# A change to a kernel

A Trainium2 kernel in raw Bass. Each change is traced through the code before it is run; then its result is given, and at the end why.

## The inputs

From the reference program:

~~~python
kernel_name = 'mk_gnn_resnorm_d1_gnn_r8_b0dc7f'
_drawn_inputs = setup_inputs
def setup_inputs(seed: int=0):
    np.random.seed(seed)
    _w = jnp.asarray
    def _rec_inputs():
        import jax
        import jax.numpy as jnp
        _gk = jax.random.key(seed)
        x = -0.000202 + 1 * jax.random.normal(jax.random.fold_in(_gk, 1), (12500, 64), jnp.float32)
        src = jax.random.randint(jax.random.fold_in(_gk, 2), (200000,), 0, 12500, jnp.int32)
        dst = jax.random.randint(jax.random.fold_in(_gk, 3), (200000,), 0, 12500, jnp.int32)
        _o = jnp.argsort(dst, stable=True)
        src = src[_o]
        dst = dst[_o]
        return (x, src, dst)
    x, src, dst = _rec_inputs()
    def _L0_gnn_setup():
        import jax, jax.numpy as jnp
        import numpy as np
        N_NODES = 12500
        N_EDGES = 150000
        HID = 64
        N_LAYERS = 3
        GAMMA = -0.45
        ZETA = 1.05
        key = jax.random.key(seed)
        ks = jax.random.split(key, 8)
        s = 0.05
        return {'features': jax.random.normal(ks[0], (N_NODES, HID), jnp.float32), 'nb_W': jax.random.normal(ks[1], (N_LAYERS, HID, HID), jnp.float32) * s, 'nb_b': jnp.zeros((N_LAYERS, HID), jnp.float32), 'self_W': jax.random.normal(ks[2], (N_LAYERS, HID, HID), jnp.float32) * s, 'self_b': jnp.zeros((N_LAYERS, HID), jnp.float32), 'att1_W': jax.random.normal(ks[3], (N_LAYERS, 2 * HID, HID), jnp.float32) * s, 'att1_b': jnp.zeros((N_LAYERS, HID), jnp.float32), 'att2_W': jax.random.normal(ks[4], (N_LAYERS, HID, 1), jnp.float32) * s, 'att2_b': jnp.zeros((N_LAYERS, 1), jnp.float32), 'row': jax.random.randint(ks[5], (N_EDGES,), 0, N_NODES, jnp.int32), 'col': jax.random.randint(ks[6], (N_EDGES,), 0, N_NODES, jnp.int32)}
    _L0_gnn_all = _L0_gnn_setup()
    _L0_gnn_in = {k: v for k, v in _L0_gnn_all.items() if k in ('nb_W', 'nb_b', 'self_W', 'self_b', 'att1_W', 'att1_b', 'att2_W', 'att2_b')}
    del _L0_gnn_all
    return {'x': x, 'src': src, 'dst': dst, 'L0_gnn_nb_W': _L0_gnn_in['nb_W'], 'L0_gnn_nb_b': _L0_gnn_in['nb_b'], 'L0_gnn_self_W': _L0_gnn_in['self_W'], 'L0_gnn_self_b': _L0_gnn_in['self_b'], 'L0_gnn_att1_W': _L0_gnn_in['att1_W'], 'L0_gnn_att1_b': _L0_gnn_in['att1_b'], 'L0_gnn_att2_W': _L0_gnn_in['att2_W'], 'L0_gnn_att2_b': _L0_gnn_in['att2_b']}
def setup_inputs(seed=0):
    import zlib
    import numpy as np
    out = dict(_drawn_inputs(seed))
    spreads = {'L0_gnn_nb_b': (0.0, 0.8),
     'L0_gnn_self_b': (0.0, 0.8),
     'L0_gnn_att1_b': (0.0, 0.8),
     'L0_gnn_att2_b': (0.0, 0.8)}
    factors = {'L0_gnn_nb_W': 8.0, 'L0_gnn_self_W': 8.0, 'L0_gnn_att1_W': 8.0, 'L0_gnn_att2_W': 8.0}
    for name, (base, spread) in spreads.items():
        noise = np.random.default_rng([zlib.crc32(name.encode()), seed]).standard_normal(out[name].shape)
        drawn = base * np.exp(spread * noise) if base else spread * noise
        out[name] = jnp.asarray(drawn.astype(out[name].dtype))
    for name, factor in factors.items():
        out[name] = (out[name] * factor).astype(out[name].dtype)
    return out
~~~

## The kernel

This version passes the check below. Parts that the changes do not touch are left out, as marked.

~~~python
import math
import struct
from contextlib import ExitStack
import concourse.bass as bass
from concourse import mybir
F32 = mybir.dt.float32
BF16 = mybir.dt.bfloat16
I32 = mybir.dt.int32
ALU = mybir.AluOpType
ACT = mybir.ActivationFunctionType
AX = mybir.AxisListType
ds = bass.ds
GAMMA, ZETA = -0.45, 1.05
PARTS = 128
def ceil_div(a, b):
    return -(-a // b)
class Steps:
    def __init__(self, sem, base=0):
        self.sem, self.base, self.n = sem, base, 0
    def mark(self, instruction):
        self.n += 1
        return instruction.then_inc(self.sem, 1)
    def wait(self, engine):
        engine.wait_ge(self.sem, self.base + self.n)
def build(nc, x, src, dst, nb_W, nb_b, self_W, self_b, att1_W, att1_b, att2_W, att2_b, out):
    NODES, HID = x.shape
    EDGES = src.shape[0]
    LAYERS = nb_W.shape[0]
    U = 8
    GRP = 4
    BLOCKS = ceil_div(NODES, PARTS)
    NODE_STEPS = ceil_div(BLOCKS, 2 * GRP)
    NB = NODE_STEPS * 2 * GRP
# ... lines 34 to 53 left out
    HIST_STEPS = ceil_div(BLOCKS, 2)
# ... lines 55 to 66 left out
    with ctx:
        def sb(name, shape, dt):
            return ctx.enter_context(nc.sbuf_tensor(name, shape, dt))
        def sem(name):
            return ctx.enter_context(nc.semaphore(name))
        def two(name):
            return [sem(f"{name}{h}") for h in range(2)]
        def four(name):
            return [sem(f"{name}{h}") for h in range(4)]
        qx_table = nc.dram_tensor("qx_table", (TABLE, 2 * HID), F32, kind="Internal").ap()
# ... lines 77 to 79 left out
        qx_rows = qx_table.rearrange("(p b) d -> p b d", p=PARTS)
# ... lines 81 to 86 left out
        ident_f = sb("ident_f", [PARTS, PARTS], F32)
# ... lines 88 to 93 left out
        x_cur = sb("x_cur", [PARTS, NB, HID], F32)
        total = sb("total", [PARTS, NB, HID], F32)
        acc = sb("acc", [PARTS, NB + U, HID], F32)
        p_all = sb("p_all", [PARTS, NB, HID], F32)
        p3 = p_all[:, :, :].rearrange("p b d -> p (b d)").bitcast(BF16)
        d_node = sb("d_node", [PARTS, NB], F32)
        d3 = sb("d3", [PARTS, 3, NB], BF16)
        rows_sum = sb("rows_sum", [PARTS, NB], F32)
        stat = sb("stat", [PARTS, 4, NB], F32)
# ... lines 103 to 115 left out
        acc_flat = acc[:, :, :].rearrange("p b d -> p (b d)")
        lane_row, lane_lo, lane_hi = (acc_flat[:, k * (TILES + AHEAD):(k + 1) * (TILES + AHEAD)].bitcast(I32)
                                      for k in range(3))
        keys = [acc_flat[:, h * COLS:(h + 1) * COLS] for h in range(2)]
        hits = [acc_flat[:, 2 * COLS + h * EW // 2:2 * COLS + (h + 1) * EW // 2].bitcast(BF16)[:, 0:ECOLS] for h in range(2)]
        down = acc_flat[:, 2 * COLS + EW:2 * COLS + EW + PARTS]
# ... lines 122 to 136 stand in the diff
        def ring(name, shape, dt):
            return [sb(f"{name}{h}", shape, dt) for h in range(2)]
        onehots = sb("onehots", [PARTS, 4 * U, PARTS], BF16)
        hot_a, hot_b = ([onehots[:, h * U:(h + 1) * U, :] for h in (first, first + 1)] for first in (0, 2))
        onehot_t = ring("onehot_t", [PARTS, U, PARTS], F32)
# ... lines 142 to 145 left out
        hidden = ring("hidden", [PARTS, U, HID], F32)
        small = ring("small", [PARTS, 8, U], F32)
        mask3 = ring("mask3", [PARTS, U, 3], BF16)
        rows_now = ring("rows_now", [PARTS, U], F32)
        rows_a, rows_b = rows_now, ring("rows_b", [PARTS, U], F32)
        g_hot = sb("g_hot", [PARTS, U, PARTS], F32)
        k_weight = ring("k_weight", [PARTS, 2, U], F32)
# ... lines 153 to 160 left out
        k_hot = [sb("k_hot0", [PARTS, U, PARTS], F32), in_p3([U, PARTS], F32),
                 spare[:, 0:U * PARTS].rearrange("p (k m) -> p k m", m=PARTS)]
        g_x = spare[:, U * PARTS:U * PARTS + U * HID].rearrange("p (k d) -> p k d", d=HID)
        got = ring("got", [PARTS, U, 2 * HID], F32) + [g_hot, k_hot[0]]
        k_cols = [in_p3([U, PARTS], BF16) for _ in range(3)]
# ... lines 166 to 175 stand in the diff
        bank = [ctx.enter_context(nc.psum_tensor(f"bank{i}", [PARTS, 512], F32)) for i in range(8)]
        bank_t = bank[0][:, :].bitcast(BF16).rearrange("p (k m) -> p k m", k=U)
        bank_p = [bank[2 + h][:, :].rearrange("p (k d) -> p k d", k=U) for h in range(2)]
        bank_r = bank[6]
        bank_d = [bank[4 + c][:, :].rearrange("p (k m) -> p k m", k=U // 2) for c in range(3)]
        s_rows, s_load = sem("s_rows"), sem("s_load")
        pool_go, pe_go, dve_go, sp_go = sem("pool_go"), sem("pe_go"), sem("dve_go"), sem("sp_go")
        s_iota, s_const, s_open = sem("s_iota"), sem("s_const"), sem("s_open")
        s_chain, s_hits, s_hitsum = sem("s_chain"), two("s_hits"), two("s_hitsum")
        s_hist, s_tiles, s_need = sem("s_hist"), sem("s_tiles"), sem("s_need")
        s_stage, s_turn, s_even, s_odd, s_lo, s_edges = (
# ... lines 187 to 195 stand in the diff
            sem("a_hot"), sem("a_tr"), sem("a_trc"), sem("a_p"),
            sem("a_sum"), sem("a_sig"), sem("a_m3"), sem("a_row"))
        a_ch, a_rows, a_hotb = sem("a_ch"), sem("a_rows"), sem("a_hotb")
        m_rows, m_ch, m_sqrt, m_d, m_y, m_yst = (
            sem("m_rows"), sem("m_ch"), sem("m_sqrt"), sem("m_d"), sem("m_y"), sem("m_yst"))
        g_idx, g_got, g_w, g_o, g_acc = two("g_idx"), two("g_got"), sem("g_w"), sem("g_o"), sem("g_acc")
        k_colin, k_xin, k_o = ([sem(f"{name}{c}") for c in range(3)] for name in ("k_colin", "k_xin", "k_o"))
        k_away = sem("k_away")
        k_onehot = [sem("k_onehot_dve"), sem("k_onehot_act")]
        k_rows, k_sel, k_wt, k_w, k_xs, g_xs, k_acc = (
            sem("k_rows"), sem("k_sel"), sem("k_wt"), sem("k_w"), sem("k_xs"), sem("g_xs"),
            [sem(f"k_acc{c}") for c in range(3)])
        l_end = sem("l_end")
        f_ch, f_mid, f_sq, f_var, f_sqrt, f_out, f_done = (
            sem("f_ch"), sem("f_mid"), sem("f_sq"), sem("f_var"), sem("f_sqrt"), sem("f_out"), sem("f_done"))
# ... lines 211 to 216 stand in the diff
            return l * (QUADS + (i % 3 == 2)) + (quad + (i // 3 + 1 + (i % 3 == 2)))
        def summed(l, quad, i):
            return k_o[i % 3], nth(l, quad, i)
# ... lines 220 to 227 left out
        def turned_out(n, q):
            return bank[q][:, :].rearrange("p (c m) -> p c m", m=PARTS)
# ... lines 230 to 235 left out
        def _(sp):
            def load(to, of):
                loads[0] += 16
                sp.dma_start(to, of).then_inc(s_load, 16)
            sp.wait_ge(s_open, 1)
            for to, of, signal in ((row_in, src, s_rows), (col_in, dst, s_load)):
                sp.dma_start(to[:, 0:EC], of[0:EC * PARTS].rearrange("(p c) -> p c", c=EC)).then_inc(signal, 16)
                if EREST:
                    sp.dma_start(to[0:EREST, EC:EC + 1],
                                 of[EC * PARTS:EDGES].rearrange("(p c) -> p c", c=1)).then_inc(signal, 16)
            loads[0] += ROW_LOADS
# ... lines 247 to 274 stand in the diff
                        sp.sem_inc(sp_go, 1)
                        sp.dma_start(kept_x[ds((b * 3 + j) * PARTS, PARTS), :].rearrange("p (k d) -> p k d", k=U),
                                     got[j][:, :, HID:2 * HID]).then_inc(a_kept[j], 16)
                sp.wait_ge(m_y, l + 1)
                sp.dma_start(y_table.rearrange("(p b) d -> p b d", p=PARTS), x_cur[:, :, :]).then_inc(m_yst, 16)
                for j in range(3):
                    sp.wait_ge(a_kept[j], (l + 1) * (16 * QUADS))
                    sp.sem_inc(sp_go, 1)
                def load_columns(c, at):
                    sp.dma_start(k_cols[c], col_rows[ds(at, U), :].rearrange("t e -> (t e)")
                                 .partition_broadcast(PARTS).rearrange("p (t e) -> p t e", e=PARTS)).then_inc(k_colin[c], 16)
                sp.wait_ge(t_table, 16)
                for i in range(2):
                    load_columns(i, i * U)
                sp.sem_inc(sp_go, 1)
                with sp.Fori(0, B_BODIES) as b:
                    for i in range(6):
                        sp.wait_ge(k_sel, l * (2 * (K_STEPS + 1)) + (b * 6 + i) * 2)
                        sp.sem_inc(sp_go, 1)
                        load_columns((i + 2) % 3, look_step(b, i + 2) * U)
                        sp.wait_ge(*summed(l, b * 2, i - 3))
                        sp.sem_inc(sp_go, 1)
                        sp.dma_start(k_x[i % 3][:, :, :], kept_x[ds((b * 6 + i) * PARTS, PARTS), :]
                                     .rearrange("p (k d) -> p k d", k=U)).then_inc(k_xin[i % 3], 16)
            done = 0
            for c in range(PIECES):
                first, end = piece(c).start, min(piece(c).stop, FULL)
                sp.wait_ge(f_out, c + 1)
                if first < end:
                    sp.dma_start(out[first * PARTS:end * PARTS, :].rearrange("(b p) d -> p b d", p=PARTS),
                                 total[:, first:end, :]).then_inc(f_done, 16)
                    done += 16
                if LAST and piece(c).start <= FULL < piece(c).stop:
                    sp.dma_start(out[FULL * PARTS:NODES, :], total[0:LAST, FULL, :]).then_inc(f_done, 16)
                    done += 16
            sp.wait_ge(f_done, done)
        @block.gpsimd
        def _(pool):
# ... lines 313 to 330 stand in the diff
                        pool.wait_ge(a_idx[j], l * (QUADS + (j < 3)) + (b + 1))
                        pool.sem_inc(pool_go, 1)
                        for k in range(U):
                            pool.indirect_dma_start(
                                got[j][:, k, :], None, qx_table,
# ... lines 336 to 340 left out
                pool.sem_inc(pool_go, 1)
                with pool.Fori(0, B_BODIES) as b:
                    for j in range(2):
                        pool.wait_ge(g_idx[j], l * (B_BODIES + 1) + b + 1)
                        pool.sem_inc(pool_go, 1)
                        for k in range(U):
                            pool.indirect_dma_start(
                                got[j][:, k, 0:HID], None, y_table,
# ... lines 349 to 351 left out
        def _(pe):
            mm = nc.tensor.matmul
            turn = nc.tensor.transpose
            def plus(to, lhsT, rhs):
                return mm(to, lhsT, rhs, start=False, stop=True, skip_group_check=True)
            pe.wait_ge(s_const, 1)
            mm(bank[5][:, :], zeros_b[:, 0:PARTS], zeros_b[:, :], start=True, stop=True, skip_group_check=True)
            with pe.Fori(0, HIST_STEPS) as b:
                for h in range(2):
                    pe.wait_ge(s_hits[h], b + 1)
                    for at in range(0, ECOLS, 512):
                        w = min(512, ECOLS - at)
                        last = plus(bank[5][:, 0:w], band[:, ds(b * 2 + (PARTS - 2 * HIST_STEPS + h), PARTS)],
                                    hits[h][:, at:at + w])
                    last.then_inc(s_hitsum[h], 1)
            plus(bank[5][:, 0:8], zeros_b[:, 0:PARTS], zeros_b[:, 0:8]).then_inc(s_hist, 1)
            pe.wait_ge(s_tiles, 1)
            mm(bank[7][:, 0:PARTS], cnt_w[:, :], ident_f[:, :], start=True, stop=True).then_inc(s_need, 1)
            for n in range(TURNS):
                pe.wait_ge(s_stage, marks_before(n))
                of = keys[stages_before(n) % 2]
                for c in range(COLS // PARTS):
                    last = turn(bank[c // 4][:, (c % 4) * PARTS:(c % 4 + 1) * PARTS],
                                of[:, c * PARTS:(c + 1) * PARTS], ident_f[:, :])
                    if c % 4 == 3:
# ... lines 377 to 404 stand in the diff
                    pe.wait_ge(a_hot, l * (GROUPS + 2) + (g + 1))
                    pe.wait_ge(a_trc, l * (GROUPS + 2) + g)
                    for k in range(U):
                        last = turn(bank_t[:, k, :], hot_a[j][:, k, :], ident_b[:, :])
                    last.then_inc(a_tr, 1)
                def row_terms(h, g, *read):
                    pe.load(blk[h], block_of[0:1, ds(g * U, U)])
# ... lines 412 to 414 left out
                    for k in range(U):
                        last = mm(bank_p[h][:, k, :], onehot_t[h][:, k, :],
                                  p_all[:, ds(ids[k], 1), :].rearrange("p o d -> p (o d)"), start=True, stop=True)
                    last.then_inc(a_p, 1)
# ... lines 419 to 421 left out
                with pe.Fori(0, GROUPS // 2) as b:
                    for j in range(2):
# ... lines 424 to 429 left out
                        for k in range(U):
                            last = plus(bank_r[:, ds(at[k] * 4, 3)], hot_b[j][:, k, :], mask3[j][:, k, :])
                        last.then_inc(a_row, 1)
                plus(bank_r[:, 0:4], zeros_b[:, 0:PARTS], zeros_b[:, 0:4]).then_inc(m_rows, 1)
                def pick_rows(b, i):
                    k = b * 3 + i
                    pe.wait_ge(*turned(l, b, i))
                    for q in range(2):
                        n = 2 * i + q
                        if not isinstance(k, int) or n >= 3:
                            pe.wait_ge(k_sel, l * (2 * (K_STEPS + 1)) + b * 6 + (n - 2))
                        for e in range(U // 2):
                            for s in range(3):
                                last = mm(bank_d[n % 3][:, e, 0:NB], look_t[i % 3][:, q * (U // 2) + e, :],
                                          d3[:, s, :], start=(s == 0), stop=(s == 2))
                        last.then_inc(k_rows, 1)
# ... lines 446 to 452 left out
                def sum_edges(to, j, hot, rows, ready, half):
                    of = pe.snap(spot[j], min_val=0, max_val=(1 << 3 * U) - 1)
                    to_left = HID.bit_length() - 1
                    for k in range(U):
                        bits = of >> (3 * k - to_left) if 3 * k > to_left else of << (to_left - 3 * k) if 3 * k < to_left else of
                        at = pe.snap(bits & ((U - 1) * HID), min_val=0, max_val=(U - 1) * HID)
                        if k % (U // 2) == 0:
                            pe.wait_ge(ready, half + (k // (U // 2) + 1))
                        last = plus(to[:, ds(at, HID)], hot[:, k, :], rows[:, k, 0:HID])
                    return last
# ... lines 463 to 465 left out
                clear(bank[2]).then_inc(k_o[2], 1)
                spots(0)
                with pe.Fori(0, QUADS) as b:
                    m = l * QUADS + b
                    for i in range(3):
                        k = b * 3 + i
                        pe.wait_ge(*joined(l, b, i - 3))
                        clear(bank[i])
                        pe.wait_ge(k_w, l * (K_STEPS + 1) + k + 1)
                        sum_edges(bank[i], i, k_hot[i], k_x[i], k_xs, (l * K_STEPS + k) * 2).then_inc(k_o[i], 1)
# ... lines 476 to 478 left out
                        if i == 1:
                            pe.wait_ge(g_acc, m)
                            clear(bank[3])
                            pe.wait_ge(g_w, m + 1)
                            sum_edges(bank[3], 3, g_hot, g_x, g_xs, m * 2).then_inc(g_o, 1)
                        stay_busy(2)
                pe.sem_inc(pe_go, 1)
        @block.scalar
        def _(act):
            a = nc.scalar
            for n in range(TURNS):
                for q in (0, 2):
                    act.wait_ge(s_turn, 4 * n + q + 1)
# ... lines 492 to 506 stand in the diff
                    a.copy(index[j][:, :], col_id[:, j * U:(j + 1) * U]).then_inc(a_idx[j], 1)
                def keep_turned(h, g, picked_up):
                    act.wait_ge(a_tr, l * (GROUPS + 2) + (g + 1))
                    act.wait_ge(a_p, l * (GROUPS + 1) + picked_up)
                    a.copy(onehot_t[h][:, :, :], bank_t).then_inc(a_trc, 1)
                keep_turned(0, 0, 0)
                keep_turned(1, 1, 0)
                with act.Fori(0, QUADS) as b:
                    for j in range(4):
# ... lines 516 to 523 left out
                        a.copy(index[to][:, :], col_id[:, ds((g + 3) * U, U)]).then_inc(a_idx[to], 1)
                act.wait_ge(m_ch, l * 7 + 2)
                a.activation(stat[:, 0, :], rows_sum[:, :], ACT.Sqrt).then_inc(m_sqrt, 1)
                for j in range(2):
                    act.wait_ge(a_idx[j], (l + 1) * (QUADS + 1))
                    a.copy(index[j][:, :], col_id[:, (4 * j + 3) * U:(4 * j + 4) * U]).then_inc(g_idx[j], 1)
                def scale_rows(to, rows, by, signal):
                    for k in range(U):
                        last = a.activation(to[:, k, 0:HID], rows[:, k, 0:HID], ACT.Copy, scale=by(k))
                        if k % (U // 2) == U // 2 - 1:
                            last.then_inc(signal, 1)
                def look_onehot(b, i):
                    c, k = i % 3, b * 6 + i
                    sem, n = turned(l, b * 2, i)
                    act.wait_ge(*columns_in(l, b, i))
                    act.wait_ge(sem, n - 1)
                    a.activation(k_far, k_cols[c], ACT.Abs, bias=minus_part[:, :]).then_inc(k_away, 1)
                    if not isinstance(k, int):
                        act.wait_ge(k_rows, l * (2 * (K_STEPS + 2)) + (k - 2) * 2)
                    act.wait_ge(k_away, n)
                    a.activation(look_t[c], k_far, ACT.Relu, bias=one[:, :], scale=-1.0).then_inc(sem, 1)
                look_onehot(0, 1)
                with act.Fori(0, B_BODIES) as b:
                    for i in range(6):
# ... lines 548 to 557 left out
                        scale_rows(g_x, got[j], lambda k: mask[:, ds((b * 8 + (4 * j + 3)) * U + k, 1)], g_xs)
                        a.copy(index[j][:, :], col_id[:, ds((b * 8 + (4 * j + 11)) * U, U)]).then_inc(g_idx[j], 1)
            for c in range(PIECES):
                some = piece(c)
                act.wait_ge(f_mid, c + 1)
                a.activation(acc[:, some, :], total[:, some, :], ACT.Square).then_inc(f_sq, 1)
                act.wait_ge(f_var, c + 1)
                a.activation(stat[:, 2, some], stat[:, 1, some], ACT.Sqrt, bias=eps[:, :],
                             scale=1.0 / HID).then_inc(f_sqrt, 1)
        @block.vector
        def _(dve):
            v = nc.vector
            c = Steps(s_chain)
            shift = PARTS.bit_length() - 1
            def link(instruction, steps=None):
                (steps or c).mark(instruction)
                (steps or c).wait(dve)
# ... lines 575 to 581 stand in the diff
            v.memset(one[:, :], 1.0)
            v.memset(band[:, 0:PARTS - 1], 0.0)
            v.memset(band[:, PARTS - 1:PARTS], 1.0)
            v.memset(band[:, PARTS:2 * PARTS], 0.0)
# ... lines 586 to 590 left out
            v.tensor_scalar(minus_part[:, :], part_f[:, :], -1.0, None, ALU.mult)
            v.tensor_scalar(down, iota_f[:, :], -1.0, float(PARTS - 1), ALU.mult, ALU.add)
            v.tensor_scalar(ident_b[:, :], iota_f[:, :], part_f[:, :], None, ALU.is_equal)
            v.tensor_scalar(ident_f[:, :], iota_f[:, :], part_f[:, :], None, ALU.is_equal)
# ... lines 595 to 597 left out
            v.tensor_scalar(odd[:, 0:1], odd_i[:, :], -2.0, 1.0, ALU.mult, ALU.add)
            v.tensor_scalar(odd[:, 1:2], odd_i[:, :], 2.0, -1.0, ALU.mult, ALU.add).then_inc(s_const, 1)
# ... lines 600 to 603 left out
            with dve.Fori(0, HIST_STEPS) as b:
                for h in range(2):
                    dve.wait_ge(s_hitsum[h], b)
                    v.tensor_scalar(hits[h], bucket, down[:, ds(b * 2 + (PARTS - 2 * HIST_STEPS + h), 1)], None,
# ... lines 608 to 615 left out
            link(v.tensor_reduce(cnt[:, 0:1], bank[5][:, :], AX.X, ALU.add))
            link(v.tensor_scalar(cnt_i[:, 0:1], cnt[:, 0:1], float(PARTS - 1), None, ALU.add))
# ... lines 618 to 621 left out
            v.tensor_copy(cnt_w[:, :], cnt[:, 3:4].to_broadcast([PARTS, PARTS])).then_inc(s_tiles, 1)
# ... lines 623 to 632 left out
            def stage(n, bit):
                of, to = (keys[(n + h) % 2].rearrange("p (n two m) -> p n two m", two=2, m=1 << bit) for h in range(2))
# ... lines 635 to 638 left out
            def take_turned(n):
                for q in (1, 3):
                    dve.wait_ge(s_turn, 4 * n + q + 1)
                    last = v.tensor_copy(turned_to(n, q), turned_out(n, q)).then_inc(s_odd, 1)
# ... lines 643 to 646 left out
            for k in range(1, COL_BITS + 1):
# ... lines 648 to 652 left out
                elif k < COL_BITS:
                    half = keys[n % 2].rearrange("p (h m) -> p h m", h=2)
                    for h in range(2):
                        g.mark(v.tensor_scalar(half[:, h, :], half[:, h, :], odd[:, h:h + 1], None, ALU.mult))
# ... lines 657 to 667 left out
                for bit in reversed(range(COL_BITS)):
                    stage(n, bit)
                    n += 1
# ... lines 671 to 677 stand in the diff
            v.tensor_scalar(lane_row, lane_keys, ROW_AT, 2 * PARTS - 1, ALU.logical_shift_right, ALU.bitwise_and)
            v.tensor_scalar(lane_lo, lane_keys, PARTS - 1, None, ALU.bitwise_and)
            link(v.tensor_scalar(lane_hi, lane_keys, shift, PARTS - 1, ALU.logical_shift_right, ALU.bitwise_and))
            v.tensor_copy(row_lo[:, :], lane_row)
            v.tensor_copy(col_hi[:, :], lane_hi)
            link(v.scalar_tensor_tensor(out=col_id[:, :], in0=lane_lo, scalar=float(NB), in1=lane_hi,
                                        op0=ALU.mult, op1=ALU.add))
# ... lines 685 to 690 left out
            link(v.tensor_tensor(spots, by_step, by_step[:, :, 0:1].to_broadcast(steps_wide), ALU.subtract))
            v.memset(spots_of[0:1, GROUPS:GROUPS + 4], 0)
            packed = spots_of[0:1, 0:GROUPS].unsqueeze(2)
            link(v.tensor_copy(packed, spots[:, :, U - 1:U]))
            for k in reversed(range(U - 1)):
                last = v.scalar_tensor_tensor(out=packed, in0=packed, scalar=8.0, in1=spots[:, :, k:k + 1],
                                              op0=ALU.mult, op1=ALU.add)
                if k:
                    link(last)
            last.then_inc(s_edges, 1)
            dve.wait_ge(s_edges, 1)
# ... lines 702 to 722 stand in the diff
                    dve.wait_ge(a_rows, l * (2 * GROUPS + 3) + (n + 1))
                    for k in range(U):
                        last = v.tensor_scalar(to[:, k, :], iota_b[:, :], rows[:, k:k + 1], None, ALU.is_equal)
                    last.then_inc(signal, 1)
# ... lines 727 to 729 left out
                v.memset(acc[:, :, :], 0.0).then_inc(l_end, 1)
                with dve.Fori(0, QUADS) as b:
                    for j in range(4):
# ... lines 733 to 740 left out
                        v.tensor_tensor(hidden[h][:, :, :], bank_p[h], got[j][:, :, 0:HID], ALU.add).then_inc(a_add[j], 1)
                        dve.wait_ge(a_add[j], l * QUADS + (b + 1))
                        link(v.scalar_tensor_tensor(out=hidden[h][:, :, :], in0=hidden[h][:, :, :], scalar=0.0,
                                                    in1=a2_cur[:, :].unsqueeze(1).to_broadcast([PARTS, U, HID]),
                                                    op0=ALU.max, op1=ALU.mult), e)
                        link(v.tensor_reduce(sm[:, 0, :], hidden[h][:, :, :], AX.X, ALU.add), e)
                        v.tensor_scalar(sm[:, 7, :], sm[:, 0, :], b2_cur[:, :], -80.0, ALU.add,
                                        ALU.max).then_inc(a_sum, 1)
                        dve.wait_ge(a_sig, l * GROUPS + (g + 1))
                        link(v.tensor_scalar(sm[:, 5, :], sm[:, 1, :], 1.0, None, ALU.add), e)
                        link(v.reciprocal(sm[:, 6, :], sm[:, 5, :]), e)
                        link(v.tensor_scalar(sm[:, 2, :], sm[:, 6, :], ZETA - GAMMA, GAMMA, ALU.mult, ALU.add), e)
                        link(v.tensor_scalar(sm[:, 3, :], sm[:, 2, :], 0.0, 1.0, ALU.max, ALU.min), e)
                        v.tensor_copy(mask[:, ds(at, U)], sm[:, 3, :])
# ... lines 755 to 768 left out
                d_wide = d_node[:, :].unsqueeze(2).to_broadcast([PARTS, NB, HID])
                v.tensor_tensor(x_cur[:, :, :], x_cur[:, :, :], d_wide, ALU.mult).then_inc(m_y, 1)
# ... lines 771 to 774 left out
                def look_onehot(b, i):
                    k = b * 6 + i
                    dve.wait_ge(*columns_in(l, b, i))
                    if not isinstance(k, int):
# ... lines 779 to 781 left out
                def look_up(i, k, at):
                    for q in range(2):
                        dve.wait_ge(k_rows, l * (2 * (K_STEPS + 2)) + k * 2 + (q + 1))
                        if q == 0 and not isinstance(k, int):
                            dve.wait_ge(k_sel, l * (2 * (K_STEPS + 1)) + k * 2)
                        for e in range(q * (U // 2), (q + 1) * (U // 2)):
                            last = v.scalar_tensor_tensor(
                                out=picked[:, e, :], in0=iota_b[:, 0:NB], scalar=col_hi[:, ds(at + e, 1)],
                                in1=bank_d[(2 * i + q) % 3][:, e % (U // 2), 0:NB], op0=ALU.is_equal, op1=ALU.mult,
                                accum_out=k_weight[i % 2][:, 0, e:e + 1])
                        last.then_inc(k_sel, 1)
                def weigh(j, k, at):
                    dve.wait_ge(k_sel, l * (2 * (K_STEPS + 1)) + k * 2 + 2)
                    v.tensor_tensor(k_weight[j][:, 1, :], k_weight[j][:, 0, :], mask[:, ds(at, U)],
                                    ALU.mult).then_inc(k_wt, 1)
                def join(blk, sums):
                    first = dve.snap(blk, min_val=0, max_val=BLOCKS - 1)
                    some = acc[:, ds(first, U), :].rearrange("p b d -> p (b d)")
                    return v.tensor_tensor(some, some, sums[:, :], ALU.add)
                def join_last(b, i):
# ... lines 802 to 805 left out
                    join(k_blk, bank[(i - 1) % 3]).then_inc(k_acc[(i - 1) % 3], 1)
                look_onehot(0, 0)
                look_up(0, 0, 0)
                weigh(0, 0, 0)
# ... lines 810 to 816 stand in the diff
                    for i in range(6):
                        k = b * 6 + i
                        at, next_at = look_step(b, i) * U, look_step(b, i + 1) * U
                        if i % 3 == 1:
                            dve.wait_ge(g_o, l * QUADS + (b * 2 + i // 3))
                            at_g = (b * 8 + (4 * (i // 3) + 3)) * U
                            build_onehot(g_hot, row_lo[:, ds(at_g, U)]).then_inc(g_w, 1)
                            look_onehot(b, i + 2)
                        look_up(i + 1, k + 1, next_at)
                        build_onehot(k_hot[(i + 1) % 3], row_lo[:, ds(next_at, U)]).then_inc(k_w, 1)
                        join_last(b, i)
                        weigh((i + 1) % 2, k + 1, next_at)
                        dve.load(k_blk, block_of[0:1, ds(at, 1)])
                        if i % 3 == 2:
                            dve.load(g_blk, block_of[0:1, ds(at_g, 1)])
                            dve.wait_ge(*joined(l, b * 2, i - 1))
                            dve.wait_ge(g_o, l * QUADS + (b * 2 + (i // 3 + 1)))
                            join(g_blk, bank[3]).then_inc(g_acc, 1)
                join_last(B_BODIES, 0)
# ... lines 836 to 843 stand in the diff
                if c < PIECES:
                    some = piece(c)
                    mean = stat[:, 3, some].unsqueeze(2).to_broadcast(wide)
                    link(v.tensor_tensor(total[:, some, :], total[:, some, :], x_cur[:, some, :], ALU.add), e)
                    link(v.tensor_reduce(stat[:, 0, some], total[:, some, :], AX.X, ALU.add), e)
                    link(v.tensor_scalar(stat[:, 3, some], stat[:, 0, some], 1.0 / HID, None, ALU.mult), e)
                    v.tensor_tensor(total[:, some, :], total[:, some, :], mean, ALU.subtract).then_inc(f_mid, 1)
                if c > 0:
                    some = piece(c - 1)
                    scale = stat[:, 0, some].unsqueeze(2).to_broadcast(wide)
                    dve.wait_ge(f_sq, c)
                    v.tensor_reduce(stat[:, 1, some], acc[:, some, :], AX.X, ALU.add).then_inc(f_var, 1)
                    dve.wait_ge(f_sqrt, c)
                    link(v.reciprocal(stat[:, 0, some], stat[:, 2, some]), e)
                    v.tensor_tensor(total[:, some, :], total[:, some, :], scale, ALU.mult).then_inc(f_out, 1)
NAMES = {"x": "x", "src": "src", "dst": "dst", "L0_gnn_nb_W": "nb_W", "L0_gnn_nb_b": "nb_b",
         "L0_gnn_self_W": "self_W", "L0_gnn_self_b": "self_b", "L0_gnn_att1_W": "att1_W",
# ... lines 861 to 876 left out
~~~

## The check

Each version is built for the chip and then run in the instruction-level simulator with its race detector on. The run must end, and the outputs must be finite and agree with the reference within bounds. A version can fail by a data race, a semaphore race, a deadlock, NaN or inf, wrong values, a read of memory that it has not written, or a refusal by the build. The simulator fills memory that was never written with NaN and refuses most reads of bytes that still belong to an earlier tile.

## Change 1, to the kernel above

~~~diff
--- before.py
+++ after.py
@@ -122,15 +122,15 @@
         band = acc_flat[:, 2 * COLS + EW + PARTS:2 * COLS + EW + 2 * PARTS].bitcast(BF16)
         pad_keys = acc_flat[:, 2 * COLS + EW + 2 * PARTS:2 * COLS + EW + 2 * PARTS + BLOCKS]
         unused = acc_flat[:, 2 * COLS + EW + 3 * PARTS:2 * COLS + EW + 3 * PARTS + BLOCKS]
-        w_all = sb("w_all", [HID, LAYERS, 2 * HID], F32)
-        bias_all = sb("bias_all", [2 * HID, LAYERS], F32)
-        a1_all = sb("a1_all", [PARTS, LAYERS, 2 * HID], F32)
+        w_all = sb("w_all", [PARTS, LAYERS, 2, PARTS], F32)
+        bias_all = sb("bias_all", [PARTS, LAYERS, 2], F32)
+        a1_all = sb("a1_all", [PARTS, LAYERS, 2, PARTS], F32)
         b1_all = sb("b1_all", [PARTS, LAYERS, HID], F32)
         a2_all = sb("a2_all", [PARTS, LAYERS, HID], F32)
         b2_all = sb("b2_all", [PARTS, LAYERS], F32)
-        w_cur = sb("w_cur", [HID, 2 * HID], F32)
-        bias_cur = sb("bias_cur", [2 * HID, 1], F32)
-        a1_cur = sb("a1_cur", [PARTS, 2 * HID], F32)
+        w_cur = sb("w_cur", [PARTS, 2, PARTS], F32)
+        bias_cur = sb("bias_cur", [PARTS, 2], F32)
+        a1_cur = sb("a1_cur", [PARTS, 2, PARTS], F32)
         b1_cur = sb("b1_cur", [PARTS, HID], F32)
         a2_cur = sb("a2_cur", [PARTS, HID], F32)
         b2_cur = sb("b2_cur", [PARTS, 1], F32)
@@ -166,10 +166,7 @@
         k_far = in_p3([U, PARTS], BF16)
         picked = in_p3([U, NB], F32)
         k_x = [sb("k_x0", [PARTS, U, HID], F32), sb("k_x1", [PARTS, U, HID], F32), in_p3([U, HID], F32)]
-        x_t = [g_hot[0:HID, h * GRP:(h + 1) * GRP, :].rearrange("p g m -> p (g m)") for h in range(2)]
-        f_t = [k_hot[0][:, h * GRP:(h + 1) * GRP, :].rearrange("p g m -> p (g m)") for h in range(2)]
-        x_step = ring("x_step", [PARTS, GRP, HID], F32)
-        q_step = ring("q_step", [PARTS, GRP, HID], F32)
+        f_t = [hidden[h][:, :, :].rearrange("p k d -> p (k d)") for h in range(2)]
         cnt = sb("cnt", [PARTS, 4], F32)
         cnt_i = sb("cnt_i", [PARTS, 2], I32)
         cnt_w = sb("cnt_w", [PARTS, PARTS], F32)
@@ -187,9 +184,9 @@
             sem("s_stage"), sem("s_turn"), sem("s_even"), sem("s_odd"), sem("s_lo"), sem("s_edges"))
         t_table = sem("t_table")
         n_cur = sem("n_cur")
-        n_x, n_xt, n_xtc, n_f, n_fc, n_pq, n_q, n_qst = (
-            two("n_x"), two("n_xt"), two("n_xtc"), two("n_f"), two("n_fc"), two("n_pq"), two("n_q"), two("n_qst"))
-        n_xst = sem("n_xst")
+        n_x, n_xt, n_xtc, n_f, n_fc, n_pq, n_q, n_xs = (
+            sem("n_x"), sem("n_xt"), sem("n_xtc"), sem("n_f"), sem("n_fc"), sem("n_pq"), sem("n_q"), sem("n_xs"))
+        n_qst = four("n_qst")
         a_got, a_add, a_kept = four("a_got"), four("a_add"), four("a_kept")[:3]
         a_idx = four("a_idx")
         a_hot, a_tr, a_trc, a_p, a_sum, a_sig, a_m3, a_row = (
@@ -211,6 +208,13 @@
         ROW_LOADS = 16 * (1 + (EREST > 0))
         loads = [0]
         GOT = 16 * U
+        def of_step(s):
+            return slice(s * 2 * GRP, (s + 1) * 2 * GRP) if isinstance(s, int) else ds(s * 2 * GRP, 2 * GRP)
+        def stores(l, s):
+            b, j = s
+            return l * (NODE_STEPS // 4 + (j < NODE_STEPS % 4)) + b
+        def node_done(l, k, s):
+            return l * (2 * NODE_STEPS) + (s + (k * NODE_STEPS + 1))
         def piece(c):
             return slice(c * (NB // PIECES), (c + 1) * (NB // PIECES))
         def nth(l, quad, i):
@@ -247,28 +251,31 @@
             load(total[:, 0:FULL, :], x[0:FULL * PARTS, :].rearrange("(b p) d -> p b d", p=PARTS))
             if LAST:
                 load(total[0:LAST, FULL, :], x[FULL * PARTS:NODES, :])
-            load(w_all[:, :, 0:HID], nb_W.rearrange("l k m -> k l m"))
-            load(w_all[:, :, HID:2 * HID], self_W.rearrange("l k m -> k l m"))
-            load(a1_all[0:HID, :, 0:HID], att1_W[:, 0:HID, :].rearrange("l k m -> k l m"))
-            load(a1_all[HID:2 * HID, :, HID:2 * HID], att1_W[:, HID:2 * HID, :].rearrange("l k m -> k l m"))
+            for half in (slice(0, HID), slice(HID, 2 * HID)):
+                for k, w, a1 in ((0, self_W, att1_W[:, HID:2 * HID, :]), (1, nb_W, att1_W[:, 0:HID, :])):
+                    load(w_all[half, :, k, half], w.rearrange("l k m -> k l m"))
+                    load(a1_all[half, :, k, half], a1.rearrange("l k m -> k l m"))
             with nc.allow_non_contiguous_dma(reason="a few hundred biases"):
                 for l in range(LAYERS):
-                    load(bias_all[0:HID, l:l + 1], nb_b[l].rearrange("(p c) -> p c", c=1))
-                    load(bias_all[HID:2 * HID, l:l + 1], self_b[l].rearrange("(p c) -> p c", c=1))
+                    for half in (slice(0, HID), slice(HID, 2 * HID)):
+                        load(bias_all[half, l, 0:1], self_b[l].rearrange("(p c) -> p c", c=1))
+                        load(bias_all[half, l, 1:2], nb_b[l].rearrange("(p c) -> p c", c=1))
             load(b1_all[:, :, :], att1_b.partition_broadcast(PARTS))
             load(a2_all[:, :, :], att2_W.rearrange("l k o -> l (k o)").partition_broadcast(PARTS))
             load(b2_all[:, :], att2_b.rearrange("l o -> (l o)").partition_broadcast(PARTS))
             sp.wait_ge(s_lo, 1)
             sp.dma_start(col_rows.rearrange("(p t) e -> p (t e)", p=PARTS), col_lo).then_inc(t_table, 16)
             with sp.Fori(0, LAYERS) as l:
-                sp.wait_ge(n_cur, l + 1)
-                sp.dma_start(qx_rows[:, :, HID:2 * HID],
-                             x_cur[:, :, :]).then_inc(n_xst, 16)
-                sp.sem_inc(sp_go, 1)
-                with sp.Fori(0, NODE_STEPS) as b:
-                    for h in range(2):
-                        sp.wait_ge(n_q[h], l * NODE_STEPS + b + 1)
-                        sp.dma_start(qx_rows[:, ds((b * 2 + h) * GRP, GRP), 0:HID], q_step[h][:, :, :]).then_inc(n_qst[h], 16)
+                def store_step(s, b, j):
+                    sp.wait_ge(n_q, node_done(l, 0, s))
+                    sp.wait_ge(n_xs, l * NODE_STEPS + (s + 1))
+                    sp.sem_inc(sp_go, 1)
+                    sp.dma_start(qx_rows[:, of_step(s), :], got[j][:, :, :]).then_inc(n_qst[j], 16)
+                with sp.Fori(0, NODE_STEPS // 4) as b:
+                    for j in range(4):
+                        store_step(b * 4 + j, b, j)
+                for s in range(NODE_STEPS // 4 * 4, NODE_STEPS):
+                    store_step(s, s // 4, s % 4)
                 with sp.Fori(0, QUADS) as b:
                     for j in range(3):
                         sp.wait_ge(a_got[j], (l * QUADS + b + 1) * GOT)
@@ -313,18 +320,18 @@
             pool.iota(iota_i[:, :], [[1, PARTS]], base=0, channel_multiplier=0).then_inc(s_iota, 1)
             pool.iota(part_i[:, :], [[0, 1]], base=0, channel_multiplier=1).then_inc(s_iota, 1)
             with pool.Fori(0, LAYERS) as l:
-                pool.wait_ge(n_cur, l + 1)
-                pool.sem_inc(pool_go, 1)
-                with pool.Fori(0, NODE_STEPS) as b:
-                    n = l * NODE_STEPS + b
-                    for h in range(2):
-                        pool.wait_ge(n_xt[h], n)
-                        pool.sem_inc(pool_go, 1)
-                        pool.tensor_copy(x_step[h][:, :, :],
-                                         x_cur[:, ds((b * 2 + h) * GRP, GRP), :]).then_inc(n_x[h], 1)
-                for h in range(2):
-                    pool.wait_ge(n_qst[h], (l + 1) * (16 * NODE_STEPS))
-                pool.wait_ge(n_xst, (l + 1) * 16)
+                def take_x(s, b, j):
+                    pool.wait_ge(n_x, l * NODE_STEPS + (s + 1))
+                    pool.wait_ge(n_qst[j], stores(l, (b, j)) * 16)
+                    pool.sem_inc(pool_go, 1)
+                    pool.tensor_copy(got[j][:, :, HID:2 * HID], x_cur[:, of_step(s), :]).then_inc(n_xs, 1)
+                with pool.Fori(0, NODE_STEPS // 4) as b:
+                    for j in range(4):
+                        take_x(b * 4 + j, b, j)
+                for s in range(NODE_STEPS // 4 * 4, NODE_STEPS):
+                    take_x(s, s // 4, s % 4)
+                for j in range(4):
+                    pool.wait_ge(n_qst[j], stores(l + 1, (0, j)) * 16)
                 pool.sem_inc(pool_go, 1)
                 with pool.Fori(0, QUADS) as b:
                     for j in range(4):
@@ -377,28 +384,48 @@
                         last.then_inc(s_turn, 1)
             blk = [[pe.alloc_register(f"pe_blk{h}_{k}") for k in range(U)] for h in range(2)]
             spot = [pe.alloc_register(f"pe_spot{j}") for j in range(4)]
+            pe.wait_ge(s_edges, 1)
             with pe.Fori(0, LAYERS) as l:
+                def turn_nodes(s, h):
+                    pe.wait_ge(n_x, l * NODE_STEPS + (s + 1))
+                    if not isinstance(s, int) or s >= 2:
+                        pe.wait_ge(n_xtc, l * NODE_STEPS + (s - 1))
+                    for i in range(GRP):
+                        last = turn(bank[h][:, i * PARTS:(i + 1) * PARTS],
+                                    x_cur[:, s * (2 * GRP) + 2 * i:s * (2 * GRP) + 2 * i + 2, :].rearrange("p b d -> p (b d)"), ident_f[:, :])
+                    last.then_inc(n_xt, 1)
+                def first_product(k, s, h):
+                    pe.wait_ge(n_xtc, l * NODE_STEPS + (s + 1))
+                    if k or not isinstance(s, int) or s >= 2:
+                        pe.wait_ge(n_fc, node_done(l, k, s) - 2)
+                    mm(bank[2 + h][:, :], w_cur[:, k, :], acc[:, of_step(s), :].rearrange("p b d -> p (b d)"),
+                       start=True, stop=True).then_inc(n_f, 1)
+                def second_product(k, s, h):
+                    pe.wait_ge(n_fc, node_done(l, k, s))
+                    if k or not isinstance(s, int) or s >= 2:
+                        pe.wait_ge(n_q, node_done(l, k, s) - 2)
+                    for i in range(GRP):
+                        last = mm(bank[4 + h][:, i * PARTS:(i + 1) * PARTS], f_t[h][:, i * PARTS:(i + 1) * PARTS],
+                                  a1_cur[:, k, :], start=True, stop=True)
+                    last.then_inc(n_pq, 1)
+                def node_step(k, s, h, ahead):
+                    if ahead > 1 and k == 0:
+                        turn_nodes(s + 2, h)
+                    if ahead > 0:
+                        first_product(k, s + 1, 1 - h)
+                    second_product(k, s, h)
+                turn_nodes(0, 0)
+                turn_nodes(1, 1)
                 pe.wait_ge(n_cur, l + 1)
-                pe.sem_inc(pe_go, 1)
-                with pe.Fori(0, NODE_STEPS) as b:
-                    n = l * NODE_STEPS + b
-                    for h in range(2):
-                        pe.wait_ge(n_x[h], n + 1)
-                        pe.sem_inc(pe_go, 1)
-                        for i in range(GRP):
-                            last = turn(bank[h][0:HID, i * PARTS:(i + 1) * PARTS], x_step[h][:, i, :],
-                                        ident_f[:, :])
-                        last.then_inc(n_xt[h], 1)
-                    for h in range(2):
-                        pe.wait_ge(n_xtc[h], n + 1)
-                        mm(bank[2 + h][:, :], w_cur[:, :], x_t[h], start=True, stop=True).then_inc(n_f[h], 1)
-                    for h in range(2):
-                        pe.wait_ge(n_fc[h], n + 1)
-                        pe.wait_ge(n_q[h], n)
-                        for i in range(GRP):
-                            last = mm(bank[4 + h][:, i * PARTS:(i + 1) * PARTS], f_t[h][:, i * PARTS:(i + 1) * PARTS],
-                                      a1_cur[:, :], start=True, stop=True)
-                        last.then_inc(n_pq[h], 1)
+                first_product(0, 0, 0)
+                for s in range(NODE_STEPS):
+                    node_step(0, s, s % 2, NODE_STEPS - 1 - s)
+                first_product(1, 0, NODE_STEPS % 2)
+                with pe.Fori(0, NODE_STEPS // 2) as b:
+                    for s in range(2):
+                        node_step(1, b * 2 + s, (NODE_STEPS + s) % 2, 1)
+                for s in range(NODE_STEPS // 2 * 2, NODE_STEPS):
+                    node_step(1, s, (NODE_STEPS + s) % 2, 0)
                 mm(bank_r[:, :], zeros_b[:, 0:PARTS], zeros_b[:, :], start=True, stop=True,
                    skip_group_check=True).then_inc(a_row, 1)
                 def turn_hot(j, g):
@@ -492,15 +519,28 @@
                     a.copy(turned_to(n, q), turned_out(n, q)).then_inc(s_even, 1)
             act.wait_ge(s_edges, 1)
             with act.Fori(0, LAYERS) as l:
-                with act.Fori(0, NODE_STEPS) as b:
-                    n = l * NODE_STEPS + b
-                    for h in range(2):
-                        act.wait_ge(n_xt[h], n + 1)
-                        a.copy(x_t[h], bank[h][0:HID, :]).then_inc(n_xtc[h], 1)
-                    for h in range(2):
-                        act.wait_ge(n_f[h], n + 1)
-                        act.wait_ge(n_pq[h], n)
-                        a.activation(f_t[h], bank[2 + h][:, :], ACT.Relu, bias=bias_cur[:, :]).then_inc(n_fc[h], 1)
+                def keep_nodes(s, h):
+                    act.wait_ge(n_xt, l * NODE_STEPS + (s + 1))
+                    a.copy(acc[:, of_step(s), :].rearrange("p b d -> p (b d)"), bank[h][:, :]).then_inc(n_xtc, 1)
+                def hide(k, s, h):
+                    act.wait_ge(n_f, node_done(l, k, s))
+                    if k or not isinstance(s, int) or s >= 2:
+                        act.wait_ge(n_pq, node_done(l, k, s) - 2)
+                    a.activation(f_t[h], bank[2 + h][:, :], ACT.Relu, bias=bias_cur[:, k:k + 1]).then_inc(n_fc, 1)
+                def node_step(k, s, h, ahead):
+                    hide(k, s, h)
+                    if ahead > 1 and k == 0:
+                        keep_nodes(s + 2, h)
+                keep_nodes(0, 0)
+                keep_nodes(1, 1)
+                for k in range(2):
+                    for s in range(2):
+                        node_step(k, s, (k * NODE_STEPS + s) % 2, 2)
+                    with act.Fori(1, NODE_STEPS // 2 - 1) as b:
+                        for s in range(2):
+                            node_step(k, b * 2 + s, (k * NODE_STEPS + s) % 2, 2)
+                    for s in range(NODE_STEPS // 2 * 2 - 2, NODE_STEPS):
+                        node_step(k, s, (k * NODE_STEPS + s) % 2, NODE_STEPS - 1 - s)
                 for j in range(3):
                     if j < 2:
                         act.wait_ge(g_idx[j], l * (B_BODIES + 1))
@@ -575,7 +615,8 @@
             v.memset(row_in[:, EC:ECOLS], NONE * PARTS)
             v.memset(col_in[:, EC:ECOLS], PARTS << ROW_AT)
             v.memset(total[:, FULL:NB, :], 0.0)
-            v.memset(a1_all[:, :, :], 0.0).then_inc(s_open, 1)
+            v.memset(w_all[:, :, :, :], 0.0)
+            v.memset(a1_all[:, :, :, :], 0.0).then_inc(s_open, 1)
             v.memset(keys[0][:, ECOLS + BLOCKS:COLS].bitcast(I32), LAST_KEY)
             v.memset(zeros_b[:, :], 0.0)
             v.memset(eps[:, :], 1e-5)
@@ -671,7 +712,8 @@
             done, free = keys[n % 2].bitcast(I32), keys[(n + 1) % 2].bitcast(I32)
             link(v.tensor_scalar(free, done, PARTS - 1, None, ALU.bitwise_and))
             v.tensor_copy(col_lo, free).then_inc(s_lo, 1)
-            v.tensor_copy(x_cur[:, :, :], total[:, :, :])
+            for s in range(NODE_STEPS):
+                v.tensor_copy(x_cur[:, of_step(s), :], total[:, of_step(s), :]).then_inc(n_x, 1)
             take_turned(TURNS - 1)
             USED = TILES + AHEAD
             lane_keys = lanes[:, 0:USED]
@@ -702,21 +744,33 @@
             dve.wait_ge(t_table, 16)
             k_blk, g_blk = dve.alloc_register("k_blk"), dve.alloc_register("g_blk")
             with dve.Fori(0, LAYERS) as l:
-                for cur, every in ((w_cur, w_all), (a1_cur, a1_all), (b1_cur, b1_all), (a2_cur, a2_all)):
+                for cur, every in ((w_cur, w_all), (a1_cur, a1_all)):
+                    v.tensor_copy(cur[:, :, :], every[:, ds(l, 1), :, :].rearrange("p o k d -> p (o k) d"))
+                v.tensor_copy(bias_cur[:, :], bias_all[:, ds(l, 1), :].rearrange("p o k -> p (o k)")).then_inc(n_cur, 1)
+                for cur, every in ((b1_cur, b1_all), (a2_cur, a2_all)):
                     v.tensor_copy(cur[:, :], every[:, ds(l, 1), :].rearrange("p o d -> p (o d)"))
-                v.tensor_copy(bias_cur[:, :], bias_all[:, ds(l, 1)])
-                v.tensor_copy(b2_cur[:, :], b2_all[:, ds(l, 1)]).then_inc(n_cur, 1)
-                dve.wait_ge(n_cur, l + 1)
-                v.tensor_tensor(total[:, :, :], total[:, :, :], x_cur[:, :, :], ALU.add).then_inc(l_end, 1)
-                with dve.Fori(0, NODE_STEPS) as b:
-                    n = l * NODE_STEPS + b
+                v.tensor_copy(b2_cur[:, :], b2_all[:, ds(l, 1)]).then_inc(l_end, 1)
+                def give_columns(s, b, j):
+                    dve.wait_ge(n_pq, node_done(l, 0, s))
+                    dve.wait_ge(n_qst[j], stores(l, (b, j)) * 16)
+                    v.tensor_copy(got[j][:, :, 0:HID], bank[4 + j % 2][:, :].rearrange("p (b d) -> p b d", d=HID)).then_inc(n_q, 1)
+                def keep_rows(s, h):
+                    dve.wait_ge(n_pq, node_done(l, 1, s))
+                    v.tensor_tensor(p_all[:, of_step(s), :], bank[4 + h][:, :].rearrange("p (b d) -> p b d", d=HID),
+                                    b1_cur[:, :].unsqueeze(1).to_broadcast([PARTS, 2 * GRP, HID]), ALU.add).then_inc(n_q, 1)
+                    v.tensor_tensor(total[:, of_step(s), :], total[:, of_step(s), :], x_cur[:, of_step(s), :], ALU.add)
+                with dve.Fori(0, NODE_STEPS // 4) as b:
+                    for j in range(4):
+                        give_columns(b * 4 + j, b, j)
+                for s in range(NODE_STEPS // 4 * 4, NODE_STEPS):
+                    give_columns(s, s // 4, s % 4)
+                dve.wait_ge(l_end, l * 2 + 1)
+                dve.wait_ge(n_x, (l + 1) * NODE_STEPS)
+                with dve.Fori(0, NODE_STEPS // 2) as b:
                     for h in range(2):
-                        both = bank[4 + h][:, :].rearrange("p (g d) -> p g d", g=GRP)
-                        dve.wait_ge(n_pq[h], n + 1)
-                        v.tensor_tensor(p_all[:, ds((b * 2 + h) * GRP, GRP), :], both[:, :, 0:HID],
-                                        b1_cur[:, :].unsqueeze(1).to_broadcast([PARTS, GRP, HID]), ALU.add)
-                        dve.wait_ge(n_qst[h], n * 16)
-                        v.tensor_copy(q_step[h][:, :, :], both[:, :, HID:2 * HID]).then_inc(n_q[h], 1)
+                        keep_rows(b * 2 + h, (NODE_STEPS + h) % 2)
+                for s in range(NODE_STEPS // 2 * 2, NODE_STEPS):
+                    keep_rows(s, (NODE_STEPS + s) % 2)
                 def build_hot(to, rows, g, n, free, signal):
                     v.tensor_copy(rows[:, :], row_lo[:, ds(g * U, U)]).then_inc(a_rows, 1)
                     dve.wait_ge(*free)
@@ -810,7 +864,7 @@
                 for j in range(3):
                     dve.wait_ge(a_kept[j], (l + 1) * (16 * QUADS))
                 build_onehot(k_hot[0], row_lo[:, 0:U]).then_inc(k_w, 1)
-                dve.wait_ge(l_end, l * 3 + 2)
+                dve.wait_ge(l_end, l * 2 + 2)
                 dve.sem_inc(dve_go, 1)
                 dve.load(k_blk, block_of[0:1, 0:1])
                 with dve.Fori(0, B_BODIES) as b:
@@ -836,8 +890,10 @@
                 dve.wait_ge(*joined(l, B_BODIES * 2, -1))
                 dve.wait_ge(k_rows, (l + 1) * (2 * (K_STEPS + 2)))
                 dve.wait_ge(m_yst, (l + 1) * 16)
-                v.tensor_tensor(x_cur[:, :, :], acc[:, 0:NB, :], d_wide, ALU.mult).then_inc(l_end, 1)
-                dve.wait_ge(l_end, l * 3 + 3)
+                for s in range(NODE_STEPS):
+                    v.tensor_tensor(x_cur[:, of_step(s), :], acc[:, of_step(s), :], d_wide[:, of_step(s), :],
+                                    ALU.mult).then_inc(n_x, 1)
+            dve.wait_ge(n_x, (LAYERS + 1) * NODE_STEPS)
             e = Steps(f_ch)
             wide = [PARTS, NB // PIECES, HID]
             for c in range(PIECES + 1):
~~~

### Trace

1. The hunks in order.
 - Weights: `w_all`, `a1_all`, `w_cur`, `a1_cur` grow to two 128×128 matrices per layer; biases get two columns.
 - Views: `x_t`, `x_step`, `q_step` go; `f_t` moves from `k_hot[0]` onto `hidden`.
 - Semaphores: `n_x`..`n_q` become single, `n_xs` is new, `n_qst` is four, `n_xst` goes.
 - Helpers: `of_step`, `stores`, `node_done`.
 - SP: block-diagonal loads; whole `got[j]` stores to `qx_rows`.
 - Pool: `take_x` copies x into `got[j]`.
 - PE: turns to banks 0/1, products to banks 2/3 and 4/5, a new `s_edges` wait.
 - ACT: `keep_nodes` into `acc`, `hide` into `f_t`.
 - DVE: extra memset, `x_cur` in 13 pieces with `n_x`, `give_columns`, `keep_rows`, `l_end` at two per layer, last wait on `n_x`.

2. Sizes. `BLOCKS` = ceil(12500/128) = 98, `NODE_STEPS` = ceil(98/8) = 13, `NB` = 104, three layers. `of_step(12)` is 96..104, the end of `x_cur` and within the 112 blocks of `acc`. Removed per partition: two rings of 2 × 1024 B = 4096 B. Added: 2 × 1536 + 2 × 512 = 4096 B, plus 12 + 4 B of biases. Growth is 16 B before padding, and the total cannot be formed from printed lines.

3. Algebra. A turn takes two blocks, [128, 2·64], and leaves (block, feature) on partitions. Loads fill only `[half, :, k, half]`; are the other quadrants unwritten? `v.memset(w_all...)` precedes the `a1_all` memset carrying `s_open`, and SP waits `s_open` first. The product with block-diagonal `w_cur` gives (block, hidden); `f_t` chunk i against `a1_cur` gives nodes by (block, d), so column i·128 holds blocks 2i and 2i+1. k=0 pairs `self_W` with the lower half of att1, the old q; k=1 pairs `nb_W` with the upper half, the old p. Bias column 0 is `self_b`, column 1 `nb_b`, on both halves. The values agree.

4. PE schedule. Steps k=0: s=0..12, turning s+2 while s ≤ 10, so turns cover 0..12. Bank h is retaken at s=2 after `n_xtc` ≥ l·13+1, the copy of turn 0. Then `first_product(1, 0, 1)`; the Fori of six trips does 0..11 with products to 12; the tail does 12. With idx = k·13+s, banks are idx%2: at k=1, s=0, idx is 13 and h is 1, as the code passes. Transposes, products and copies are fp32, so no bf16/fp32 PSUM write rule is touched.

5. ACT schedule. `keep_nodes` 0,1; from steps 0,1 come 2,3; `Fori(1, 5)` runs steps 2..9 and keeps 4..11; the tail 10,11,12 has ahead 2,1,0 and keeps 12. For k=1 the same trips only hide. Is there a cycle? PE second product 0 needs hide 0, which needs first product 0, issued earlier. PE turn 2 needs keep 0, before hide 0. First product 1 needs keep 1, also early. Turn 12 at s=10 needs keep 10, which ACT does after hide 8. It moves on.

6. Reuse counts. `n_fc` ≥ `node_done`−2 is idx−1, the hide of idx−2, freeing bank 2+h. `n_pq` ≥ idx−1 frees `f_t[h]`. `n_q` ≥ idx−1 frees bank 4+h. At idx 13 the value is 12, whose last member is idx 11, also bank 5. DVE reads `bank[4 + j % 2]` with s = 4b+j, then `(13+h)%2`; parities match. No two engines hold a bank together.

7. `got` slots and stores. 13//4 = 3 trips and one tail step on slot 0: four stores per layer for j=0, three for the others, as `stores` counts. At l=1, b=0, j=0 the wait is 64, all of layer 0. DVE writes columns 0:64 and Pool columns 64:128, each after `n_qst[j]`; SP stores after both `n_q` and `n_xs`, so the next store cannot run under a pending wait and fill its count. The Trainium skill's DMA page says two DMAs sharing a semaphore can satisfy a wait early; here one is in flight per slot. Before gathers Pool waits all four totals, so DRAM rows have landed.

8. Pool no longer waits `n_cur`; it may write `got[0..3]` in layer 0 while DVE is still in its setup. Does any setup scratch lie there? `got` is formed after `k_hot`, and the later printed declarations view neither. `g_hot` precedes the omitted declarations, and setup lines around the stages and `by_step` are left out, so a temporary there cannot be excluded or asserted. The printed setup views are in `acc`, which Pool does not write.

9. `acc` in layer 0 holds keys and lanes. ACT waits `s_edges` before its loop and PE now does too; the DVE lines reading banks 1 and 3 in `take_turned` precede `s_edges`. `col_lo` is still read by a DMA until `t_table`; it is copied out of `keys`, but its placement is in omitted lines, so nothing is inferred.

10. `acc` across layers. DVE writes `x_cur` step s from `acc` step s and raises `n_x`; PE turns that step, then ACT overwrites the same `acc` step only. At l=1, s=0 the turn needs 14. Correct per slice. The zeroing of `acc` follows `keep_rows` of step 12, which waits `n_pq` = 26, after the last product that read `acc`.

11. Transition of the banks and aliased slots. Before `n_x`, DVE waits `joined(...)`, all `k_rows`, and has waited `g_o`, so banks 0..3 and 4..6 are quiet, `g_hot` and `k_hot[0]` are done with, and `got[0..1]` were consumed through `g_xs`. Later `hidden` is rewritten by DVE after `n_pq` 26, so PE has read `f_t`. PE reads `p_all` behind `a_hot`, built after `keep_rows`.

12. Same-engine reads on DVE. A DRAIN alone does not make a read after write safe, says the Trainium skill's VectorE page. `keep_rows` reads `b1_cur`: `l_end` ≥ 2l+1, raised by the later `b2_cur` copy. It reads `x_cur`: `n_x` ≥ (l+1)·13. After the loop the wait is 52 = 13 + 39. The `acc` memset gives 2l+2, as the changed wait says. ACT reads `bias_cur` through `n_f`, behind PE's `n_cur`. The removed `n_xst` store is replaced by the whole-row stores.

13. `x_cur` is scaled at `m_y`; have Pool's reads ended? `n_xs` gates SP's stores, `n_qst` gates the gathers, and DVE consumed those. The `y_table` DMA read is closed by `m_yst` before the new pieces. `d_wide` sliced by step keeps its shape [128, 8, 64], a legal operand.

14. Counts, parities, layout and operands hold. The riskiest access is Pool's early write to `got`, closed for later layers by `n_x` after `joined`, and in layer 0 by no printed alias. The forecast is a pass, with doubt left for omitted scratch placement.

Verdict before the run: it passes the check (chance of passing: 80 in 100).

### Result

The version passed the check.

## Why change 1 passed

A near version failed with a data race:

~~~text
PsumBankConflict: PSUM bank conflict (core 0): PE WRITE(bank0) and the earlier Activation READ(bank0) both use PSUM bank 0, partitions 0-31, and nothing orders them: the earlier instruction is Activation instruction #29 and engine PE is only synchronized with Activation instructions through #28.
Prior Instruction I-2520 : ACT TensorCopy wait:S[s_turn]>=57 out=[dt.float32@p_all_set:[[6656, 128], [1, 4], [16, 128]]] in=[dt.float32@bank0_set:[[512, 128], [1, 512]]]  update:S[s_even]++1
[cut]
~~~

From that version to this one:

~~~diff
--- before.py
+++ after.py
@@ -385,4 +385,5 @@
             blk = [[pe.alloc_register(f"pe_blk{h}_{k}") for k in range(U)] for h in range(2)]
             spot = [pe.alloc_register(f"pe_spot{j}") for j in range(4)]
+            pe.wait_ge(s_edges, 1)
             with pe.Fori(0, LAYERS) as l:
                 def turn_nodes(s, h):
~~~

The easiest place to break was PE's first write to bank 0 in layer 0. Before the change, PE's node turns stood behind `pe.wait_ge(n_cur, l + 1)`, and DVE raises `n_cur` only after `dve.wait_ge(s_edges, 1)`. Now `turn_nodes(0, 0)` comes before the `n_cur` wait and needs only `n_x` at 1. DVE raises `n_x` on the first `x_cur` piece, before `take_turned(TURNS - 1)`. At that point ACT may still be copying the last sorted turn out of banks 0 and 2.

The near version lacked only `pe.wait_ge(s_edges, 1)`. Its message names PE's write to bank0 against an ACT copy waiting `s_turn` at 57, which is 4·14 + 0 + 1, the q = 0 copy of turn 14. PE was synchronized with ACT only through #28, and that copy is #29.

With the line, PE starts its layer loop after DVE's `last.then_inc(s_edges, 1)`. That DVE waits `s_even` before this point is likely; the wait is in left-out lines. The pass and the one-line difference support it.

The deciding rule is in the message: two engines' accesses to one bank must be ordered. The Trainium skill's PSUM page agrees, per bank and quadrant, reads included. Later layers are protected by `joined(...)` and `k_rows` before the new `n_x` pieces.

On a chip. No chip run of this version is shown, and a pass in the simulator leaves that open.

The trace in hindsight. The forecast was right. Step 9 decided it by noting the `s_edges` wait on PE, but only partly: it named DVE's reads of banks 1 and 3 and `acc`, not ACT's reads of banks 0 and 2, where the near version failed. Step 14 ranked Pool's early write to `got` as the riskiest access instead. Steps 8 and 9 left the placement of setup temporaries and of `col_lo` open because lines are left out; the pass shows that the checker found no conflict there. The pass also shows that the build found space, which step 2 could not total.

To carry over. When a first PSUM write is moved ahead of an old wait and gated by a semaphore raised earlier, list every engine that still reads that bank from the preceding phase and find the wait that orders each of those reads.
